# A change to a kernel

A Trainium2 kernel in raw Bass. Each change is traced through the code before it is run; then its result is given, and at the end why.

## The inputs

From the reference program:

~~~python
kernel_name = 'mk_sandwich_d2_jaxref_r8_d1d54d'
~~~

The reference program's inputs, by name, type and shape:

~~~text
L0_attn_x: float32 [2, 512, 512]
L0_attn_w_qkv: float32 [1536, 512]
L0_attn_w_o: float32 [512, 1024]
L0_attn_qc1_w: float32 [1024, 64, 3]
L0_attn_qc1_b: float32 [1024]
L0_attn_qc2_w: float32 [1024, 1024, 3]
L0_attn_qc2_b: float32 [1024]
L0_attn_kc1_w: float32 [256, 64, 3]
L0_attn_kc1_b: float32 [256]
L0_attn_kc2_w: float32 [256, 256, 3]
L0_attn_kc2_b: float32 [256]
L0_attn_key_temp: float32 [1]
L0_ffn_gate_w: int32 [1376, 512]
L0_ffn_gate_s: float32 [1376, 1]
L0_ffn_up_w: int32 [1376, 512]
L0_ffn_up_s: float32 [1376, 1]
L0_ffn_down_w: int32 [512, 1376]
L0_ffn_down_s: float32 [512, 1]
L1_attn_in_proj_w: float32 [18560, 512]
L1_attn_conv_w: float32 [10240, 1, 4]
L1_attn_conv_b: float32 [10240]
L1_attn_dt_bias: float32 [128]
L1_attn_A_log: float32 [128]
L1_attn_D: float32 [128]
L1_attn_norm_w: float32 [8192]
L1_attn_out_proj_w: float32 [512, 8192]
L1_ffn_up: float32 [16, 32, 128]
L1_ffn_down: float32 [16, 128, 32]
L1_ffn_perm: int32 [512]
~~~

## The kernel

This version passes the check below. Parts that the changes do not touch are left out, as marked.

~~~python
from contextlib import ExitStack
import concourse.bass as bass
from concourse import mybir
ALU = mybir.AluOpType
ACT = mybir.ActivationFunctionType
AX = mybir.AxisListType
F32 = mybir.dt.float32
F32R = mybir.dt.float32r
BF16 = mybir.dt.bfloat16
I32 = mybir.dt.int32
P = 128
B, S, D = 2, 512, 512
NT = B * S // P
ZB = S // P
KD = D // P
BANK = 512
LN_EPS = 1e-5
H0, KV0, HD = 16, 4, 64
LAT, KVD = H0 * HD, KV0 * HD
QT, KVT = LAT // P, KVD // P
TAPS = 3
PADT = TAPS - 1
HF = BANK // HD
# ... lines 24 to 41 left out
        self.ps = ctx.enter_context(nc.psum_tensor("ps", [P, 8, BANK], F32))
        self.x = keep("x", [P, NT, D])
        self.ident = keep("ident", [P, P])
        self.half = keep("half", [P, P])
# ... lines 46 to 50 left out
    def sem(self, name):
        self.sems.append(self.nc.alloc_semaphore(name))
        return self.sems[-1]
# ... lines 54 to 66 left out
def product(pe, out, terms):
    for n, (a_hi, a_lo, b_hi, b_lo) in enumerate(terms):
        pe.matmul(out, a_hi, b_hi, start=(n == 0), stop=False)
        pe.matmul(out, a_hi, b_lo, start=False, stop=False)
        last = pe.matmul(out, a_lo, b_hi, start=False, stop=(n == len(terms) - 1))
    return last
def norm_vector(dve, core, s, normed, x_loaded=None, low=None):
# ... lines 74 to 81 left out
    dve.tensor_scalar(core.vare[:, :], core.mv[:, :, 1], LN_EPS, None, ALU.add).then_inc(s.vare, 1)
    dve.wait_ge(s.rstd, 1)
    for t in range(NT):
        if t >= 2:
            dve.wait_ge(s.turned, t - 1)
        dve.tensor_scalar(normed[:, t % 2, :], core.x[:, t, :], core.mv[:, t, 0:1], core.rstd[:, t:t + 1],
                          ALU.subtract, ALU.mult).then_inc(s.normed, 1)
# ... lines 89 to 92 left out
def low_part(dve, core, s, t, low):
    high_of, low_of, low_done = low
    dve.wait_ge(s.xt, t + 1)
    dve.tensor_tensor(low_of(t), core.ps[:, t % 2, :].rearrange("p (k n) -> p k n", k=KD), high_of(t),
                      ALU.subtract).then_inc(low_done, 1)
def norm_pool(pool, core, s):
    pool.wait_ge(s.vare, 1)
    pool.tensor_tensor(core.rstd[:, :], core.vare[:, :], core.half[:, 0:NT], ALU.pow).then_inc(s.rstd, 1)
def norm_tensor(pe, core, s, normed, low_done=None):
# ... lines 102 to 109 left out
def norm_scalar(act, core, s, xt_of):
    for t in range(NT):
        act.wait_ge(s.turned, t + 1)
        act.activation(xt_of(t), core.ps[:, t % 2, :].rearrange("p (k n) -> p k n", k=KD), ACT.Copy).then_inc(s.xt, 1)
# ... lines 114 to 121 left out
def add_vector(dve, core, s, t, src, scaled):
    dve.bn_stats(core.stats[:, t, :], src).then_inc(s.stats, 1)
# ... lines 124 to 126 left out
    dve.tensor_scalar(core.vare[:, t:t + 1], core.mv[:, t, 1:2], LN_EPS, None, ALU.add).then_inc(s.vare, 1)
# ... lines 128 to 130 left out
    dve.tensor_scalar(scaled[:, t % 2, :], src, core.mv[:, t, 0:1], core.rstd[:, t:t + 1],
                      ALU.subtract, ALU.mult).then_inc(s.scaled, 1)
def add_pool(pool, core, s, t, scaled, at=None):
    at = t if at is None else at
    pool.wait_ge(s.vare, t + 1)
    pool.tensor_tensor(core.rstd[:, t:t + 1], core.vare[:, t:t + 1], core.half[:, 0:1], ALU.pow).then_inc(s.rstd, 1)
    pool.wait_ge(s.scaled, t + 1)
    pool.tensor_tensor(core.x[:, at, :], core.x[:, at, :], scaled[:, t % 2, :], ALU.add).then_inc(s.added, 1)
def attention(core, x_in, w_qkv, w_o, w_c1q, w_c1k, b_c1, w_c2q, w_c2k, b_c2q, b_c2k, key_temp,
# ... lines 140 to 146 stand in the diff
            return outer.enter_context(nc.sbuf_tensor(name, shape, dt))
        q_tok = keep("q_tok", [P, NT, H0, HD])
        k_tok = keep("k_tok", [P, NT, KV0, HD])
        v_tok = keep("v_tok", [P, NT, KVD])
        neg = keep("neg", [P, P])
        with ExitStack() as inner:
            def sb(name, shape, dt=F32):
                return inner.enter_context(nc.sbuf_tensor(name, shape, dt))
            q1 = sb("q1", [P, QT, B, 2, 1 + S // 2])
            k1 = sb("k1", [P, KVT, B, PADT + S])
            head_sum = sb("head_sum", [P, 2, B, S])
            w2 = sb("w2", [P, RAWS, TAPS, BANK])
            w2k = sb("w2k", [P, KVT, TAPS, KVD])
            sel = sb("sel", [P, BANK + KVD])
# ... lines 161 to 163 left out
            w1 = q_flat[:, XTN:XTN + NA * TAPS * P].rearrange("p (m t o) -> p m t o", m=NA, t=TAPS)
# ... lines 165 to 174 left out
            w2_loaded = [core.sem(f"a_w2_loaded{i}") for i in range(RAWS)]
# ... lines 176 to 189 left out
            with nc.Block() as blk:
                @blk.sync
                def _(sp):
                    sp.dma_start(core.ident[:, :], c_ident).then_inc(ident_loaded, 16)
                    for i in range(NT // 2):
                        sp.dma_start(x[:, 2 * i:2 * i + 2, :],
                                     x_in[2 * i * P:(2 * i + 2) * P, :].rearrange("(t p) d -> p t d", p=P)).then_inc(x_loaded[i], 16)
                    sp.dma_start(wqkv[:, :, :], w_qkv.rearrange("(k p) o -> p k o", p=P)).then_inc(wqkv_loaded, 16)
                    sp.dma_start(b1[:, :], b_c1).then_inc(b1_loaded, 16)
                    sp.dma_start(w1[:, 0:QT, :, :], w_c1q.rearrange("m p t o -> p m t o")).then_inc(w1_loaded, 16)
                    sp.dma_start(w1[:, QT:NA, :, :], w_c1k.rearrange("m p t o -> p m t o")).then_inc(w1_loaded, 16)
                    sp.dma_start(sel[:, :], c_sel).then_inc(small_loaded, 16)
                    for c in range(RAWS):
                        sp.dma_start(w2[:, c, :, :], w_c2q[0, :, c * TAPS:(c + 1) * TAPS, :]).then_inc(w2_loaded[c], 16)
# ... lines 204 to 206 left out
                def _(pool):
                    pool.memset(core.half[:, :], -0.5).then_inc(half_set, 1)
# ... lines 209 to 215 left out
                def _(dve):
                    norm_vector(dve, core, ln, normed, x_loaded)
                    for m in range(NA):
# ... lines 219 to 221 left out
                        src = pre[:, m % 2, :, PADT:]
                        if first:
                            dve.tensor_copy(acc, src).then_inc(summed, 1)
                        else:
                            dve.wait_ge(summed, m)
                            dve.tensor_tensor(acc, acc, src, ALU.add).then_inc(summed, 1)
# ... lines 228 to 231 left out
                def _(act):
                    norm_scalar(act, core, ln, lambda t: xt[:, :, t // ZB, 1 + (t % ZB) * P:1 + (t % ZB + 1) * P])
                    act.wait_ge(b1_loaded, 16)
                    def store_conv1(m):
                        for b in range(B):
                            act.wait_ge(c1_ready, 2 * m + b + 1)
                            if m < QT:
                                act.activation(q1[:, m, b, :, 1:], ps[:, 4 + b, :].rearrange("p (j e) -> p e j", e=2),
                                               ACT.Identity, bias=b1[:, m:m + 1]).then_inc(c1_done, 1)
                            else:
                                act.activation(k1[:, m - QT, b, PADT:], ps[:, 4 + b, :], ACT.Identity,
                                               bias=b1[:, m:m + 1]).then_inc(c1_done, 1)
                    for m in range(NA):
                        for b in range(B):
# ... lines 246 to 249 left out
                            act.activation(pre[:, m % 2, b, PADT:], ps[:, (2 * m + b) % 4, :], ACT.Copy).then_inc(pre_done, 1)
# ... lines 251 to 254 left out
                def _(pe):
# ... lines 256 to 260 left out
                    def conv1(m):
                        for b in range(B):
# ... lines 263 to 265 left out
                            for tap in range(TAPS):
                                last = pe.matmul(ps[:, 4 + b, :], w1[:, m, tap, :], pre[:, m % 2, b, tap:tap + S],
                                                 start=(tap == 0), stop=(tap == TAPS - 1))
# ... lines 269 to 293 left out
            early.close()
            cos = sb("cos", [P, 2, ZB, HD // 2])
            sin = sb("sin", [P, 2, ZB, HD // 2])
# ... lines 297 to 306 stand in the diff
            rot = sb("rot", [P, 4, HF, HD // 2])
            ss = sb("ss", [P, HF])
# ... lines 309 to 323 stand in the diff
            ss_done = core.sem("a_ss_done")
            ssc_done = core.sem("a_ssc_done")
            rn_done = core.sem("a_rn_done")
            rnt_done = core.sem("a_rnt_done")
            unit_done = core.sem("a_unit_done")
            rot_done = core.sem("a_rot_done")
# ... lines 330 to 364 stand in the diff
                        rope_q(2 * JT + 2 * j + e)
                rope_q(4 * JT)
            with nc.Block() as blk:
                @blk.sync
                def _(sp):
                    with nc.allow_non_contiguous_dma(reason="rope tables, once"):
                        for table, src in ((cos, c_cos), (sin, c_sin)):
                            sp.dma_start(table[:, 0, :, :], src.rearrange("(z p) j -> p z j", p=P)).then_inc(rope_loaded, 16)
                            sp.dma_start(table[:, 1, :, :].rearrange("p (z e) j -> p z (e j)", e=2),
                                         src.rearrange("(z p e) j -> p z (e j)", p=P, e=2)).then_inc(rope_loaded, 16)
                    sp.dma_start(bk[:, :], b_c2k.partition_broadcast(P)).then_inc(rope_loaded, 16)
                    sp.dma_start(bq[:, :], b_c2q.partition_broadcast(P)).then_inc(rope_loaded, 16)
                    sp.dma_start(temp[:, :], key_temp.partition_broadcast(P)).then_inc(rope_loaded, 16)
# ... lines 378 to 386 stand in the diff
                        else:
                            sp.dma_start(w2[:, r % RAWS, 0:TAPS:2, :], taps[:, 0:TAPS:2, :]).then_inc(w2_loaded[r % RAWS], 16)
                @blk.tensor
                def _(pe):
                    pe.wait_ge(small_loaded, 48)
                    for u in range(NK):
# ... lines 393 to 395 left out
                        dst = ps[:, u % 4, 0:KVD]
                        for c in range(KVT):
                            for tap in range(TAPS):
                                pe.matmul(dst, k1[:, c, b, z * P + tap:(z + 1) * P + tap], w2k[:, c, tap, :],
                                          start=(c == 0 and tap == 0), stop=False)
                        pe.matmul(dst, head_sum[:, 0, b, z * P:(z + 1) * P], sel[:, BANK:],
                                  start=False, stop=True).then_inc(c2_ready, 1)
# ... lines 403 to 426 stand in the diff
                                last.then_inc(pass_ready, 1)
                            if c == QT - 1 and closing:
                                for e in range(2):
                                    tokens = head_sum[:, 1, b, half * 2 * P + e:(half + 1) * 2 * P:2]
                                    last = pe.matmul(ps[:, 2 * j + e, :], tokens, sel[:, 0:BANK], start=False, stop=True)
                                last.then_inc(pass_ready, 1)
                    for r in range(NI - TAIL):
                        item(r, range(JT))
                    for j in range(JT):
                        for r in range(NI - TAIL, NI):
                            item(r, [j])
                @blk.vector
                def _(dve):
# ... lines 440 to 469 stand in the diff
                            for e in range(2):
                                dve.scalar_tensor_tensor(out=part(n, j, e), in0=part(n, j, e), scalar=0.5, in1=ps[:, 2 * j + e, :],
                                                         op0=ALU.mult, op1=ALU.add).then_inc(final_done, 1)
                    def first(u):
# ... lines 474 to 476 left out
                        dve.tensor_tensor(raw[:, u % 2, :, :].rearrange("p h d -> p (h d)"), ps[:, u % 4, 0:KVD], bk[:, :],
                                          ALU.add).then_inc(raw_done, 1)
                    def measure(u):
                        kind, n, t, e = units[u]
                        heads = KV0 if kind == "k" else HF
# ... lines 482 to 484 left out
                        dve.tensor_reduce(ss[:, 0:heads], sq[:, 0:heads, :], AX.X, ALU.add).then_inc(ss_done, 1)
# ... lines 486 to 488 left out
                        dve.tensor_scalar(ssc[:, 0:heads], ss[:, 0:heads], 1e-24, 1.0 if kind == "k" else float(HD),
                                          ALU.max, ALU.mult).then_inc(ssc_done, 1)
                    def scale(u):
                        kind, n, t, e = units[u]
                        heads = KV0 if kind == "k" else HF
                        dve.wait_ge(rn_done, u + 1)
                        if kind == "k":
                            dve.tensor_scalar(rnt[:, 0:heads], rn[:, 0:heads], temp[:, 0:1], None, ALU.mult).then_inc(rnt_done, 1)
                            dve.wait_ge(rnt_done, u + 1)
                            src, by = raw[:, u % 2, :, :], rnt
                        else:
                            src, by = q_tok[:, tile_of(t, e), n * HF:(n + 1) * HF, :], rn
                        if u >= 2:
                            dve.wait_ge(rot_done, 4 * (u - 1))
                        dve.tensor_tensor(unit[:, u % 2, 0:heads, :], src, by[:, 0:heads].unsqueeze(2).to_broadcast([P, heads, HD]),
                                          ALU.mult).then_inc(unit_done, 1)
                    def turn(u):
                        kind, n, t, e = units[u]
                        heads = KV0 if kind == "k" else HF
                        dst = k_tok[:, t, :, :] if kind == "k" else q_tok[:, tile_of(t, e), n * HF:(n + 1) * HF, :]
                        dve.wait_ge(rot_done, 4 * (u + 1))
                        dve.wait_ge(unit_done, u + 1)
                        for half, op in ((0, ALU.subtract), (1, ALU.add)):
                            dve.tensor_tensor(dst[:, :, half * HD // 2:(half + 1) * HD // 2], rot[:, 2 * half, 0:heads, :],
                                              rot[:, 2 * half + 1, 0:heads, :], op).then_inc(rope_done, 1)
                    def rope_k():
# ... lines 515 to 524 left out
                    def rope_q(v):
                        u = NK + v
                        if v < 4 * JT:
                            measure(u)
                        if v >= 1:
                            turn(u - 1)
                        if v < 4 * JT:
                            scale(u)
# ... lines 533 to 551 stand in the diff
                            heads, src = KV0, raw[:, u % 2, :, :]
                            act.wait_ge(raw_done, u + 1)
                        else:
                            heads, src = HF, q_tok[:, tile_of(t, e), n * HF:(n + 1) * HF, :]
                            act.wait_ge(final_done, u - NK + 1)
                        if u >= 1:
                            act.wait_ge(ss_done, u)
                        act.activation(sq[:, 0:heads, :], src, ACT.Square).then_inc(sq_done, 1)
                    def rope_k():
                        for u in range(NK):
                            square(u)
                        act.wait_ge(rope_loaded, 16 * 7)
                        act.activation(bq[:, :], bq[:, :], ACT.Copy, scale=2.0).then_inc(bias_twice, 1)
# ... lines 565 to 571 stand in the diff
                        p, n, c = pass_of(r)
# ... lines 573 to 590 stand in the diff
                        pool.wait_ge(ssc_done, u + 1)
                        if u >= 1:
                            pool.wait_ge(unit_done, u)
                        pool.tensor_tensor(rn[:, 0:heads], ssc[:, 0:heads], core.half[:, 0:heads], ALU.pow).then_inc(rn_done, 1)
# ... lines 595 to 597 left out
                        pair = unit[:, u % 2, 0:heads, :].rearrange("p h (j e) -> p h j e", e=2)
                        which, z = (0, t % ZB) if kind == "k" else (1, t % 2 * 2 + e)
# ... lines 600 to 603 left out
                    def rope_k():
# ... lines 605 to 607 left out
                    def rope_q(v):
                        if v < 4 * JT:
                            rope(NK + v)
                    schedule(prepare, rope_k, lambda p, j: None, rope_q)
        with ExitStack() as inner:
            def sb(name, shape, dt=F32):
                return inner.enter_context(nc.sbuf_tensor(name, shape, dt))
            GQ = H0 // KV0
            wo = sb("wo", [P, QT, D])
            k_twice = sb("k_twice", [P, NT, KV0, 2, HD])
            qt = sb("qt", [P, QT, B * S])
# ... lines 619 to 624 left out
            ot = q_tok[:, :, :, :].rearrange("p t h d -> p (t h d)").rearrange("p (f n) -> p f n", f=QT)
# ... lines 626 to 633 left out
            rsum_done = core.sem("a_rsum_done")
            prob_done = core.sem("a_prob_done")
            pt_ready = core.sem("a_pt_ready")
            pt_done = core.sem("a_pt_done")
# ... lines 638 to 644 stand in the diff
            NU = len(units)
            tiles_before = [0]
            for b, z, kv in units:
                tiles_before.append(tiles_before[-1] + z + 1)
            order = [b * ZB + z for b, z, kv in units if kv == 0]
            PV_BANK, OUT_BANK = 6, 7
            NW = QT // KV0
            LAG = 3
            with nc.Block() as blk:
# ... lines 654 to 660 stand in the diff
                        for j in range(TURNS):
                            n = t * TURNS + j
                            if n == TURNS - 1:
# ... lines 664 to 666 left out
                            for i in range(4):
                                if j < TURNS - 1:
                                    src = q_tok[:, t, 8 * j + 2 * i:8 * j + 2 * i + 2, :].rearrange("p h d -> p (h d)")
                                else:
                                    src = k_twice[:, t, i, :, :].rearrange("p e d -> p (e d)")
                                last = pe.transpose(ps[:, n % 4, i * P:(i + 1) * P], src, core.ident[:, :])
                            last.then_inc(turn_ready, 1)
                    pe.wait_ge(turn_done, NT * TURNS)
                    def scores(u):
                        b, z, kv = units[u]
                        wide = (z + 1) * P
                        for i in range(GQ):
                            h = kv * GQ + i
                            at = slice((h % 2) * HD, (h % 2 + 1) * HD)
# ... lines 681 to 706 left out
                    def project(n):
# ... lines 708 to 715 left out
                        for f in range(part * NW, (part + 1) * NW):
                            last = pe.matmul(ps[:, OUT_BANK, :], ot[:, f, t * P:(t + 1) * P], wo[:, f, :],
                                             start=(f == 0), stop=(f == QT - 1))
# ... lines 719 to 730 left out
                def _(act):
                    for t in range(NT):
                        for j in range(TURNS):
                            n = t * TURNS + j
                            at = t // 2 * 2 * P + t % 2
                            dst = qt[:, 4 * j:4 * j + 4, at:at + 2 * P - 1:2] if j < TURNS - 1 else kt[:, :, t * P:(t + 1) * P]
                            act.wait_ge(turn_ready, n + 1)
                            act.activation(dst, ps[:, n % 4, :].rearrange("p (i n) -> p i n", i=4), ACT.Copy).then_inc(turn_done, 1)
                    for u in range(NU + 1):
# ... lines 740 to 751 left out
                        if u >= 1:
                            for k in range(units[u - 1][1] + 1):
# ... lines 754 to 757 left out
                                act.activation(prob_t[:, (u - 1) % 2, k, :, :],
                                               ps[:, 4 + n % 2, :].rearrange("p (i n) -> p i n", i=GQ), ACT.Copy).then_inc(pt_done, 1)
                @blk.vector
                def _(dve):
                    def top(u, i):
# ... lines 763 to 766 left out
                        dve.tensor_tensor(own, own, neg[:, :], ALU.add).then_inc(masked, 1)
# ... lines 768 to 786 left out
                    def add(j):
# ... lines 788 to 792 left out
                    for u in range(NU + KV0 + LAG):
# ... lines 794 to 802 left out
                        if u >= KV0 + LAG and (u - KV0 - LAG) % KV0 == KV0 - 1:
                            add((u - KV0 - LAG) // KV0)
                @blk.gpsimd
                def _(pool):
                    for u in range(NU + KV0 + LAG):
                        if u < NU:
                            b, z, kv = units[u]
                            for i in range(GQ):
                                pool.wait_ge(rsum_done, u * GQ + i + 1)
                                p = prob[:, u % 2, i, 0:(z + 1) * P]
                                pool.tensor_tensor(p, p, rsum[:, u % 2, i:i + 1].to_broadcast([P, (z + 1) * P]),
# ... lines 814 to 821 stand in the diff
    with ExitStack() as inner:
        def sb(name, shape, dt=F32):
            return inner.enter_context(nc.sbuf_tensor(name, shape, dt))
        RING = 3
# ... lines 826 to 831 left out
        w_lo = sb("f_w_lo", [P, RING, 2, KD, P], F32R)
        wd_lo = sb("f_wd_lo", [P, FT, D], F32R)
        w_hi = sb("f_w_hi", [P, RING, 2, KD, P], F32R)
# ... lines 835 to 838 left out
        act_gate = sb("act_gate", [P, 2, BANK])
# ... lines 840 to 845 left out
        wd_loaded, scales_loaded, w_high, w_low, wd_high, wd_low = (core.sem("f_" + n) for n in (
            "wd_loaded", "scales_loaded", "w_high", "w_low", "wd_high", "wd_low"))
# ... lines 848 to 852 left out
        with nc.Block() as blk:
            @blk.sync
            def _(sp):
                def weights(f):
                    if f >= RING:
                        sp.wait_ge(up_ready, B * (f - RING + 1))
                    for i, src in enumerate((w_gate, w_up)):
                        sp.dma_start(w_int[:, f % RING, i, :, :], src[f]).then_inc(w_loaded[f % RING], 16)
                for f in range(RING):
                    weights(f)
                for v, src in ((sg, s_gate), (su, s_up), (sd, s_down.partition_broadcast(P))):
                    sp.dma_start(v[:, :], src).then_inc(scales_loaded, 16)
# ... lines 865 to 868 left out
            def _(dve):
                norm_vector(dve, core, ln, normed, low=(lambda t: xt_hi[:, :, t * P:(t + 1) * P].bitcast(F32),
                                                        lambda t: xt_lo[:, :, t * P:(t + 1) * P], xt_lo_done))
                def cut_weights(f):
                    dve.wait_ge(w_high, f + 1)
                    dve.tensor_tensor(w_lo[:, f % RING, :, :, :], w_int[:, f % RING, :, :, :],
                                      w_hi[:, f % RING, :, :, :].bitcast(F32), ALU.subtract).then_inc(w_low, 1)
                    dve.wait_ge(wd_high, f + 1)
                    dve.tensor_tensor(wd_lo[:, f, :], wd_int[:, f, :], wd_hi[:, f, :].bitcast(F32),
                                      ALU.subtract).then_inc(wd_low, 1)
# ... lines 879 to 889 left out
                def cut_low(t):
# ... lines 891 to 893 left out
                    dve.tensor_tensor(h_lo[:, t % 2, :, :], h[:, :, t * P:(t + 1) * P], h_hi[:, t % 2, :, :].bitcast(F32),
                                      ALU.subtract).then_inc(h_low, 1)
# ... lines 896 to 910 left out
            def _(act):
                def cut_high(f):
                    act.wait_ge(w_loaded[f % RING], 32 * (f // RING + 1))
                    act.activation(w_hi[:, f % RING, :, :, :], w_int[:, f % RING, :, :, :], ACT.Copy).then_inc(w_high, 1)
                    if f == 0:
                        act.wait_ge(wd_loaded, 16)
                    act.activation(wd_hi[:, f, :], wd_int[:, f, :], ACT.Copy).then_inc(wd_high, 1)
# ... lines 918 to 930 left out
                for t in range(NT):
# ... lines 932 to 934 left out
                    act.activation(h_hi[:, t % 2, :, :], h[:, :, t * P:(t + 1) * P], ACT.Copy).then_inc(h_high, 1)
            @blk.tensor
            def _(pe):
                norm_tensor(pe, core, ln, normed, xt_lo_done)
                pe.wait_ge(xt_lo_done, NT)
                for n in range(FT * B):
# ... lines 941 to 944 left out
                    if b == 0:
                        pe.wait_ge(w_low, f + 1)
                    cols = slice(b * S, (b + 1) * S)
# ... lines 948 to 960 left out
def state_space(core, w_conv_in, w_gate_in, w_dt, w_out1, chan_wb, dt_bias, a_log, norm_w, c_keep):
    nc, ps, x = core.nc, core.ps, core.x
# ... lines 963 to 967 left out
    with ExitStack() as outer:
# ... lines 969 to 975 left out
        with ExitStack() as inner:
            def sb(name, shape, dt=F32):
                return inner.enter_context(nc.sbuf_tensor(name, shape, dt))
# ... lines 979 to 1019 left out
            with nc.Block() as blk:
# ... lines 1021 to 1061 left out
                def _(pe):
# ... lines 1063 to 1065 left out
                    for b in range(B):
                        cols = slice(b * S, (b + 1) * S)
# ... lines 1068 to 1089 left out
                def _(dve):
# ... lines 1091 to 1093 left out
                    dve.tensor_tensor(wdt_lo[:, :, :], wdt[:, :, :], wdt_hi[:, :, :].bitcast(F32),
                                      ALU.subtract).then_inc(wdt_cut, 1)
# ... lines 1096 to 1098 left out
                    dve.tensor_scalar(den[:, :], e[:, :], 2.0, None, ALU.add).then_inc(sp_done, 1)
# ... lines 1100 to 1108 left out
                    for i, k in enumerate(range(TERMS - 1, 0, -1)):
                        dve.wait_ge(sp_done, 5 + i)
                        dve.scalar_tensor_tensor(out=poly[:, (i + 1) % 2, :], in0=poly[:, i % 2, :], scalar=1.0 / (2 * k + 1),
                                                 in1=s2[:, :], op0=ALU.add, op1=ALU.mult).then_inc(sp_done, 1)
                    at = (TERMS - 1) % 2
                    dve.wait_ge(sp_done, 4 + TERMS)
                    dve.scalar_tensor_tensor(out=den[:, :], in0=poly[:, at, :], scalar=1.0, in1=s1[:, :],
                                             op0=ALU.add, op1=ALU.mult).then_inc(sp_done, 1)
                    dve.tensor_scalar(rec[:, :], u[:, :], 0.0, None, ALU.max).then_inc(sp_done, 1)
                    dve.wait_ge(sp_done, 6 + TERMS)
                    dve.scalar_tensor_tensor(out=s2[:, :], in0=den[:, :], scalar=2.0, in1=rec[:, :],
                                             op0=ALU.mult, op1=ALU.add).then_inc(sp_done, 1)
# ... lines 1121 to 1127 left out
                    for t in range(NT):
                        dve.tensor_tensor_scan(cum_t[:, t * P:(t + 1) * P], ones[:, :], a_t[:, t * P:(t + 1) * P], 0.0,
                                               ALU.mult, ALU.add).then_inc(cum_done, 1)
# ... lines 1131 to 1139 left out
                    for i in range(2):
                        dve.wait_ge(turned, 5 + i)
                        dve.tensor_tensor(rest[:, i * BANK:(i + 1) * BANK].rearrange("p (t g i) -> p t g i", t=4, g=G1),
                                          ps[:, i, :].rearrange("p (t g i) -> p t g i", t=4, g=G1),
                                          scal[:, CUM, :, 4 * i:4 * i + 4, :].rearrange("p g t i -> p t g i"),
                                          ALU.subtract).then_inc(scal_done, 1)
# ... lines 1146 to 1149 left out
        with ExitStack() as inner:
            def sb(name, shape, dt=F32):
                return inner.enter_context(nc.sbuf_tensor(name, shape, dt))
            RING, MIXES, GATES, YS = 4, 6, 5, 3
# ... lines 1154 to 1208 left out
            def wait(eng, name, g, b, j):
                value = (g * B + b) * PER[name] + j
                if value > 0:
                    eng.wait_ge(s[name], value)
# ... lines 1213 to 1232 left out
            def cols(z):
                return slice(z * P, (z + 1) * P)
            def loads(sp, g, b, k):
# ... lines 1236 to 1240 left out
                def unit(n):
# ... lines 1242 to 1289 left out
            def on_tensor(pe, g, b, k):
# ... lines 1291 to 1329 left out
                def project(bb, i):
# ... lines 1331 to 1333 left out
                    for z in range(ZB):
                        if i == 0:
                            wait(pe, "acc_done", g, bb, z + 1 - ZB)
                        a_hi, a_lo = y_hi[:, i % 2, cols(z)], y_lo[:, i % 2, cols(z)]
# ... lines 1338 to 1404 left out
            def on_scalar(act, g, b, k):
                main = g < G1
                def cut_in(n):
                    act.wait_ge(win_loaded[n % RING], g * (16 * B * CT // RING) + 16 * (n // RING + 1))
                    act.activation(w_in_hi[:, n % RING, :, :], w_in_raw[:, n % RING, :, :], ACT.Copy).then_inc(s["win_high"], 1)
                def cut_gate(bb, i):
                    act.wait_ge(wg_loaded[i % RING], g * (16 * B * GT // RING) + 16 * (bb * GT // RING + i // RING + 1))
                    act.activation(w_g_hi[:, i % RING, :, :], w_g_raw[:, i % RING, :, :], ACT.Copy).then_inc(s["wg_high"], 1)
                def cut_out(f):
# ... lines 1414 to 1416 left out
                    act.activation(w_o_hi[:, f, :], w_o_raw[:, f, :], ACT.Copy, scale=nw[:, f:f + 1]).then_inc(s["wo_high"], 1)
# ... lines 1418 to 1450 left out
                def copy_bt():
                    wait(act, "bt_ready", g, b, 1)
                    act.activation(bt[:, :, :], ps[:, SPARE_C, :].rearrange("p (z n) -> p z n", z=ZB), ACT.Copy).then_inc(s["bt_done"], 1)
                def high(bb, i):
# ... lines 1455 to 1457 left out
                    act.activation(y_hi[:, i % 2, :], y[:, y_at(g, bb, i), :], ACT.Copy).then_inc(s["hi_done"], 1)
# ... lines 1459 to 1490 left out
            def on_vector(dve, g, b, k):
# ... lines 1492 to 1507 left out
                def mean(bb):
                    wait(dve, "sum_ready", g, bb, 1)
                    dve.tensor_scalar(mse[:, :], ps[:, SPARE_D, SUMS:SUMS + ZB], 1.0 / FG, RMS_EPS, ALU.mult, ALU.add).then_inc(s["mse_done"], 1)
# ... lines 1511 to 1523 left out
                def tap(bb, j, n):
# ... lines 1525 to 1530 left out
                    dve.scalar_tensor_tensor(out=to, in0=ps[:, j % 2, 0:S - back], scalar=chan[:, bb % B, j, K1 - 1 - back:K1 - back],
                                             in1=to, op0=ALU.mult, op1=ALU.add).then_inc(s["taps_done"], 1)
                def skip(bb, i):
# ... lines 1534 to 1537 left out
                    dve.scalar_tensor_tensor(out=y[:, y_at(g, bb, i), :], in0=feat[:, i % RING, :], scalar=chan[:, bb % B, i + 2, K1 + 1:K1 + 2],
                                             in1=ps[:, SPARE_D, :], op0=ALU.mult, op1=ALU.add).then_inc(s["skip_done"], 1)
                def carry(bb, i):
                    wait(dve, "st_ready", g, bb, i + 1)
                    wait(dve, "yo_ready", g, bb, i - 1)
                    dve.tensor_copy(state[:, i % 2, 0, :], ps[:, SPARE_C, cols(0)]).then_inc(s["state_first"], 1)
# ... lines 1544 to 1700 left out
        with ExitStack() as inner:
            x_old = inner.enter_context(nc.sbuf_tensor("s_x_old", [P, NT, D], F32))
            scaled = inner.enter_context(nc.sbuf_tensor("s_scaled", [P, NT, D], F32))
            x_back = core.sem("s_x_back")
# ... lines 1705 to 1734 left out
def head_mlp(core, w_up2, w_down2, perm, c_iota, out):
    nc, ps, x = core.nc, core.ps, core.x
    QH = P // DH2
    NB = B * KD
    with ExitStack() as inner:
        def sb(name, shape, dt=F32):
            return inner.enter_context(nc.sbuf_tensor(name, shape, dt))
# ... lines 1742 to 1774 left out
        with nc.Block() as blk:
# ... lines 1776 to 1791 left out
            def _(dve):
# ... lines 1793 to 1813 left out
                def low(t):
                    dve.wait_ge(ln.xt, t + 1)
                    cols = slice(t * P, (t + 1) * P)
# ... lines 1817 to 1990 left out
    for name, src, tiles in (("w_c1q", "L0_attn_qc1_w", QT), ("w_c1k", "L0_attn_kc1_w", KVT)):
# ... lines 1992 to 2048 left out
        core = Core(nc, ctx)
# ... lines 2050 to 2071 left out
~~~

## The check

Each version is built for the chip and then run in the instruction-level simulator with its race detector on. The run must end, and the outputs must be finite and agree with the reference within bounds. A version can fail by a data race, a semaphore race, a deadlock, NaN or inf, wrong values, a read of memory that it has not written, or a refusal by the build. The simulator fills memory that was never written with NaN and refuses most reads of bytes that still belong to an earlier tile.

## Change 1, to the kernel above

~~~diff
--- before.py
+++ after.py
@@ -140,7 +140,7 @@
               c_ident, c_neg, c_sel, c_cos, c_sin):
     nc, ps, x = core.nc, core.ps, core.x
     NA = QT + KVT
-    RAWS, WS, PAIRS, JT = 2, 3, S // 2, NT // 2
+    RAWS, WS, PAIRS, JT = 3, 3, S // 2, NT // 2
     NI = 4 * QT
     with ExitStack() as outer:
         def keep(name, shape, dt=F32):
@@ -297,10 +297,10 @@
             bq = sb("bq", [P, LAT])
             bk = sb("bk", [P, KVD])
             temp = sb("temp", [P, 1])
-            t_hi = sb("t_hi", [P, WS, 2, B, PAIRS], F32R)
-            t_lo = sb("t_lo", [P, WS, 2, B, PAIRS], F32R)
-            w_hi = sb("w_hi", [P, WS, 2, BANK], F32R)
-            w_lo = sb("w_lo", [P, WS, 2, BANK], F32R)
+            tx = sb("tx", [P, WS, 2, B, PAIRS])
+            mixed = sb("mixed", [P, WS, 2, BANK])
+            ends = sb("ends", [P, 2, BANK])
+            sums = sb("sums", [P, 2, BANK])
             raw = sb("raw", [P, 2, KV0, HD])
             sq = sb("sq", [P, HF, HD])
             unit = sb("unit", [P, 2, HF, HD])
@@ -309,15 +309,11 @@
             ssc = sb("ssc", [P, HF])
             rn = sb("rn", [P, HF])
             rnt = sb("rnt", [P, HF])
-            x_flat = x[:, :, :].rearrange("p t d -> p (t d)")
-            ends = x_flat[:, 0:2 * BANK].rearrange("p (i n) -> p i n", i=2)
-            mixed = x_flat[:, 2 * BANK:6 * BANK].rearrange("p (i k n) -> p i k n", i=2, k=2)
-            t_raw = x_flat[:, 6 * BANK:8 * BANK].rearrange("p (k b n) -> p k b n", k=2, b=B)
             rope_loaded = core.sem("a_rope_loaded")
             bias_twice = core.sem("a_bias_twice")
-            ends_done, mixed_done, w_high, w_low, t_one, t_two, t_high, t_low, item_done, pass_ready, early_done, part_done, final_done = (
-                core.sem("a_" + name) for name in ("ends_done", "mixed_done", "w_high", "w_low", "t_one", "t_two", "t_high", "t_low",
-                                                   "item_done", "pass_ready", "early_done", "part_done", "final_done"))
+            ends_done, mixed_done, t_one, t_two, item_done, pass_ready, early_done, part_done, final_done = (
+                core.sem("a_" + name) for name in ("ends_done", "mixed_done", "t_one", "t_two", "item_done", "pass_ready",
+                                                   "early_done", "part_done", "final_done"))
             c2_ready = core.sem("a_c2_ready")
             raw_done = core.sem("a_raw_done")
             sq_done = core.sem("a_sq_done")
@@ -330,35 +326,36 @@
             rope_done = core.sem("a_rope_done")
             NK = NT
             units = [("k", 0, t, 0) for t in range(NT)] + [("q", n, j, e) for n in range(2) for j in range(JT) for e in range(2)]
-            INNER = 2 * QT
             def inner_item(r):
-                return r < INNER
+                return r // QT % 2 == 0
+            def inner_before(r):
+                return r // (2 * QT) * QT + min(r % (2 * QT), QT)
             def tile_of(j, e):
                 return j // 2 * ZB + j % 2 * 2 + e
             def part(n, j, e):
                 return q_tok[:, tile_of(j, e), n * HF:(n + 1) * HF, :].rearrange("p h d -> p (h d)")
             def pass_of(r):
-                return r // QT, r // QT % 2, r % QT
+                return r // QT, r // QT // 2, r % QT
             def wait_pass(eng, p, j):
-                if p < 2 and j == JT - 1:
+                if p % 2 == 0 and j == JT - 1:
                     eng.wait_ge(item_done, (p + 1) * QT)
                 else:
-                    eng.wait_ge(pass_ready, (JT - 1) * min(p, 2) + JT * max(p - 2, 0) + j + 1)
+                    eng.wait_ge(pass_ready, (JT - 1) * ((p + 1) // 2) + JT * (p // 2) + j + 1)
             START = 2
-            ROPE_AT = 3 * QT + 2
+            ROPE_AT = 2 * QT + 2
             TAIL = WS
             def schedule(prepare, rope_k, evict, rope_q):
                 for r in range(START):
                     prepare(r)
                 rope_k()
-                for r in range(START, ROPE_AT + 2 * JT):
+                for r in range(START, NI + 2):
                     if r < NI:
                         prepare(r)
                     if r % QT == 1 and QT < r < NI:
                         for j in range(JT):
                             evict(r // QT - 1, j)
-                    if r >= ROPE_AT:
-                        rope_q(r - ROPE_AT)
+                    if r >= ROPE_AT and r % 2 == 0:
+                        rope_q((r - ROPE_AT) // 2)
                 for j in range(JT):
                     evict(3, j)
                     for e in range(2):
@@ -378,9 +375,9 @@
                     for r in range(RAWS, NI):
                         p, n, c = pass_of(r)
                         if inner_item(r - RAWS):
-                            sp.wait_ge(mixed_done, 2 * (r - RAWS + 1))
+                            sp.wait_ge(mixed_done, 2 * inner_before(r - RAWS + 1))
                         else:
-                            sp.wait_ge(w_low, r - RAWS + 1)
+                            sp.wait_ge(item_done, r - RAWS + 1)
                         taps = w_c2q[n, :, c * TAPS:(c + 1) * TAPS, :]
                         if inner_item(r):
                             sp.dma_start(w2[:, r % RAWS, :, :], taps).then_inc(w2_loaded[r % RAWS], 16)
@@ -403,24 +400,24 @@
                     def item(r, tiles):
                         p, n, c = pass_of(r)
                         closing = not inner_item(r)
-                        pe.wait_ge(w_low, r + 1)
-                        pe.wait_ge(t_low, r + 1)
+                        pe.wait_ge(t_one, r + 1)
+                        pe.wait_ge(t_two, r + 1)
+                        if closing:
+                            pe.wait_ge(w2_loaded[r % RAWS], 16 * (r // RAWS + 1))
+                        else:
+                            pe.wait_ge(mixed_done, 2 * inner_before(r + 1))
                         for j in tiles:
                             b, half = divmod(j, 2)
-                            cols = slice(half * P, (half + 1) * P)
                             if c == 0 and p == 0 and j == 0:
                                 pe.wait_ge(raw_done, NK)
-                            if c == 0 and 1 <= p <= 2:
-                                pe.wait_ge(part_done, 2 * (JT * (p - 1) + j + 1))
-                            if c == 0 and p == 3:
+                            if c == 0 and closing:
+                                pe.wait_ge(part_done, 2 * (JT * n + j + 1))
+                            if c == 0 and p == 2:
                                 pe.wait_ge(final_done, 2 * (j + 1))
                             for kind in range(2):
-                                dst = ps[:, 2 * j + kind, :]
-                                a_hi, a_lo = t_hi[:, r % WS, kind, b, cols], t_lo[:, r % WS, kind, b, cols]
-                                pe.matmul(dst, a_hi, w_hi[:, r % WS, kind, :], start=(c == 0), stop=False)
-                                pe.matmul(dst, a_hi, w_lo[:, r % WS, kind, :], start=False, stop=False)
-                                last = pe.matmul(dst, a_lo, w_hi[:, r % WS, kind, :], start=False,
-                                                 stop=(c == QT - 1 and not closing))
+                                taps = w2[:, r % RAWS, 2 * kind, :] if closing else mixed[:, r % WS, kind, :]
+                                last = pe.matmul(ps[:, 2 * j + kind, :], tx[:, r % WS, kind, b, half * P:(half + 1) * P], taps,
+                                                 start=(c == 0), stop=(c == QT - 1 and not closing))
                             if j == JT - 1:
                                 last.then_inc(item_done, 1)
                             elif c == QT - 1 and not closing:
@@ -440,30 +437,23 @@
                     def prepare(r):
                         p, n, c = pass_of(r)
                         even, odd = q1[:, c, :, 0, :], q1[:, c, :, 1, :]
-                        if r >= 1:
-                            dve.wait_ge(t_low, r)
+                        if r >= WS:
+                            dve.wait_ge(item_done, r - WS + 1)
                         if inner_item(r):
-                            dve.tensor_tensor(t_raw[:, 0, :, :], odd[:, :, 0:PAIRS], even[:, :, 1:], ALU.add).then_inc(t_one, 1)
-                            dve.wait_ge(ends_done, r + 1)
-                            if r >= 2:
-                                dve.wait_ge(w_low, r - 1)
+                            dve.tensor_tensor(tx[:, r % WS, 0, :, :], odd[:, :, 0:PAIRS], even[:, :, 1:], ALU.add).then_inc(t_one, 1)
+                            dve.wait_ge(ends_done, inner_before(r + 1))
                             for kind, op in ((0, ALU.add), (1, ALU.subtract)):
-                                dve.tensor_tensor(mixed[:, r % 2, kind, :], ends[:, r % 2, :], w2[:, r % RAWS, 1, :],
+                                dve.tensor_tensor(mixed[:, r % WS, kind, :], ends[:, r % 2, :], w2[:, r % RAWS, 1, :],
                                                   op).then_inc(mixed_done, 1)
-                            src = mixed[:, r % 2, :, :]
                         else:
-                            dve.tensor_tensor(t_raw[:, 0, :, :], even[:, :, 0:PAIRS], even[:, :, 1:], ALU.subtract).then_inc(t_one, 1)
-                            src = w2[:, r % RAWS, 0:TAPS:2, :]
-                        dve.wait_ge(w_high, r + 1)
-                        dve.tensor_tensor(w_lo[:, r % WS, :, :], src, w_hi[:, r % WS, :, :].bitcast(F32),
-                                          ALU.subtract).then_inc(w_low, 1)
+                            dve.tensor_tensor(tx[:, r % WS, 0, :, :], even[:, :, 0:PAIRS], even[:, :, 1:], ALU.subtract).then_inc(t_one, 1)
                     def evict(p, j):
-                        n = p % 2
+                        n = p // 2
                         wait_pass(dve, p, j)
-                        if p < 2:
-                            both = unit[:, j % 2, :, :].rearrange("p h d -> p (h d)")
+                        if p % 2 == 0:
+                            both = sums[:, j % 2, :]
                             dve.tensor_tensor(both, ps[:, 2 * j, :], bq[:, n * BANK:(n + 1) * BANK], ALU.add).then_inc(early_done, 1)
-                            dve.wait_ge(early_done, JT * p + j + 1)
+                            dve.wait_ge(early_done, JT * n + j + 1)
                             dve.tensor_tensor(part(n, j, 0), both, ps[:, 2 * j + 1, :], ALU.add).then_inc(part_done, 1)
                             dve.tensor_tensor(part(n, j, 1), both, ps[:, 2 * j + 1, :], ALU.subtract).then_inc(part_done, 1)
                         else:
@@ -533,19 +523,6 @@
                     schedule(prepare, rope_k, evict, rope_q)
                 @blk.scalar
                 def _(act):
-                    def prepare(r):
-                        p, n, c = pass_of(r)
-                        if r >= WS:
-                            act.wait_ge(item_done, r - WS + 1)
-                        act.wait_ge(t_one, r + 1)
-                        act.wait_ge(t_two, r + 1)
-                        act.activation(t_hi[:, r % WS, :, :, :], t_raw[:, :, :, :], ACT.Copy).then_inc(t_high, 1)
-                        if inner_item(r):
-                            act.wait_ge(mixed_done, 2 * (r + 1))
-                            act.activation(w_hi[:, r % WS, :, :], mixed[:, r % 2, :, :], ACT.Copy).then_inc(w_high, 1)
-                        else:
-                            act.wait_ge(w2_loaded[r % RAWS], 16 * (r // RAWS + 1))
-                            act.activation(w_hi[:, r % WS, :, :], w2[:, r % RAWS, 0:TAPS:2, :], ACT.Copy).then_inc(w_high, 1)
                     def square(u):
                         kind, n, t, e = units[u]
                         if kind == "k":
@@ -565,7 +542,7 @@
                     def rope_q(v):
                         if v < 4 * JT:
                             square(NK + v)
-                    schedule(prepare, rope_k, lambda p, j: None, rope_q)
+                    schedule(lambda r: None, rope_k, lambda p, j: None, rope_q)
                 @blk.gpsimd
                 def _(pool):
                     def prepare(r):
@@ -573,18 +550,15 @@
                         even, odd = q1[:, c, :, 0, :], q1[:, c, :, 1, :]
                         if inner_item(r):
                             pool.wait_ge(w2_loaded[r % RAWS], 16 * (r // RAWS + 1))
-                            if r >= 2:
-                                pool.wait_ge(mixed_done, 2 * (r - 1))
+                            if inner_before(r) >= 2:
+                                pool.wait_ge(mixed_done, 2 * inner_before(r) - 2)
                             pool.tensor_tensor(ends[:, r % 2, :], w2[:, r % RAWS, 0, :], w2[:, r % RAWS, 2, :], ALU.add).then_inc(ends_done, 1)
-                        if r >= 1:
-                            pool.wait_ge(t_low, r)
+                        if r >= WS:
+                            pool.wait_ge(item_done, r - WS + 1)
                         if inner_item(r):
-                            pool.tensor_tensor(t_raw[:, 1, :, :], even[:, :, 1:], odd[:, :, 0:PAIRS], ALU.subtract).then_inc(t_two, 1)
+                            pool.tensor_tensor(tx[:, r % WS, 1, :, :], even[:, :, 1:], odd[:, :, 0:PAIRS], ALU.subtract).then_inc(t_two, 1)
                         else:
-                            pool.tensor_tensor(t_raw[:, 1, :, :], odd[:, :, 1:], odd[:, :, 0:PAIRS], ALU.subtract).then_inc(t_two, 1)
-                        pool.wait_ge(t_high, r + 1)
-                        pool.tensor_tensor(t_lo[:, r % WS, :, :, :], t_raw[:, :, :, :], t_hi[:, r % WS, :, :, :].bitcast(F32),
-                                           ALU.subtract).then_inc(t_low, 1)
+                            pool.tensor_tensor(tx[:, r % WS, 1, :, :], odd[:, :, 1:], odd[:, :, 0:PAIRS], ALU.subtract).then_inc(t_two, 1)
                     def rope(u):
                         kind, n, t, e = units[u]
                         heads = KV0 if kind == "k" else HF
@@ -638,7 +612,6 @@
             pv_ready = core.sem("a_pv_ready")
             ot_done = core.sem("a_ot_done")
             wo_ready = core.sem("a_wo_ready")
-            x_back = core.sem("a_x_back")
             ad = AddSems(core, "a_add")
             TURNS = (QT + KV0) // 4
             units = [(b, z, kv) for b in range(B) for z in reversed(range(ZB)) for kv in range(KV0)]
@@ -654,7 +627,6 @@
                 @blk.sync
                 def _(sp):
                     sp.dma_start(wo[:, :, :], w_o.rearrange("(k p) o -> p k o", p=P)).then_inc(wo_loaded, 16)
-                    sp.dma_start(x[:, :, :], x_in.rearrange("(t p) d -> p t d", p=P)).then_inc(x_back, 16)
                 @blk.tensor
                 def _(pe):
                     for t in range(NT):
@@ -814,8 +786,6 @@
                                                    ALU.mult).then_inc(prob_done, 1)
                         if u >= KV0 + LAG and (u - KV0 - LAG) % KV0 == KV0 - 1:
                             j = (u - KV0 - LAG) // KV0
-                            if j == 0:
-                                pool.wait_ge(x_back, 16)
                             add_pool(pool, core, ad, j, scaled, order[j])
 def feed_forward(core, w_gate, w_up, w_down, s_gate, s_up, s_down):
     nc, ps, x = core.nc, core.ps, core.x
~~~

### Trace

1. The hunks, in order.
 - H1: `RAWS` 2 to 3, which widens `w2` and adds one `w2_loaded` semaphore.
 - H2: `t_hi`, `t_lo`, `w_hi`, `w_lo` (F32R) go; `tx`, `mixed`, `ends`, `sums` (F32) come.
 - H3: the views on `x` (`ends`, `mixed`, `t_raw`) go, with semaphores `w_high`, `w_low`, `t_high`, `t_low`.
 - H4: pass order, `inner_before`, `pass_of`, `wait_pass`, `ROPE_AT`, `schedule`.
 - H5: the `sp` waits before a `w2` reload.
 - H6: PE `item`: two fp32 matmuls per tile instead of six, with new waits on banks 0 to 7.
 - H7: DVE `prepare` and `evict`.
 - H8, H9: ACT loses `prepare`.
 - H10: Pool `prepare`.
 - H11 to H13: `x_back`, its DMA and its wait go.

2. H1 and H2, space. Per partition, the four old buffers took 4 × 12288 = 49152 bytes. The new ones take 12288 + 12288 + 4096 + 4096 = 32768. `w2` grows by 3·512·4 = 6144. The second block therefore shrinks by 10240 bytes. The first block only grows: core about 17.8 K, outer 49664, inner 32896 + 8224 + 8192 + 18432 + 6144 + 3072 = 76960. The early buffers, by the shapes in use (a QKV weight of 24576, `pre` about 8224), bring it near 177 K. The Trainium skill's SBUF page gives about 208 KiB usable. The early declarations are left out, but some 35 K of room remains.

3. H1, first loads. `for c in range(RAWS)` loads `w_c2q[0, :, c * TAPS...]` for c = 0, 1, 2, and new `pass_of` gives r = 0, 1, 2 as n = 0, c = r. The slot data match. The list `w2_loaded` is also built from `RAWS`.

4. H4, pass numbering. QT = 8, NI = 32. Items 0-7 are inner n=0, 8-15 closing n=0, 16-23 inner n=1, 24-31 closing n=1. `inner_before(r)` gives 0 at 0, 8 at 8, 8 at 16, 13 at 21, 16 at 24 and 16 at 32, which is the number of inner items below r.
 Does `wait_pass` count correctly? An inner pass emits 3 `pass_ready` (j = 3 takes the `elif` away and raises `item_done`), a closing pass emits 4. For p = 1: 3 + j + 1. For p = 2: 3 + 4 + j + 1, with j = 3 using `item_done` 24. For p = 3: 6 + 4 + j + 1. All agree with the emission order.

5. H4, the rope schedule. `range(2, 34)` with `r >= 18 and r % 2 == 0` gives r = 18, 20, ..., 32, so v = 0..7. The tail calls 8..15 and then 16. No unit is dropped. Unit v = 0 needs `final_done` 1, raised in `evict(1, 0)`, which DVE runs at r = 17. The order holds on DVE, ACT and Pool, since all three use the same `schedule`.

6. H5, slot reuse of `w2`. For r = 3, item 0 is inner: wait `mixed_done` 2. The second `mixed` write of item 0 follows `dve.wait_ge(ends_done, ...)`, so both Pool's read of taps 0 and 2 and DVE's read of tap 1 are over. For r = 11, item 8 is closing: wait `item_done` 9, after PE's last read of slot 2. For r = 19, item 16: `mixed_done` 2·9 = 18, correct. For r = 31, `item_done` 29: items 0..28 precede the tail, so the tail's slots 2, 0, 1 (items 29, 30, 31) can all be loaded.
 Load counts: item 16 in slot 1 waits 16·6 = 96, and loads 1, 4, 7, 10, 13, 16 make six. The next load on that slot is issued only after consumers of the previous one, so a wait never sees a mix of two DMAs.

7. H7 and H10, slot reuse of `tx` and `mixed`. Both producers wait `item_done, r - WS + 1`. At r = 3 that is 1, so item 0 is finished on PE. `item_done` is attached to the j = 3, kind = 1 matmul, and the TensorE page states that matmuls complete in program order, so all reads of slot r%3 are over. At r = 31 the value is 29, met before the tail. `mixed[r % WS]` at r = 16 reuses a slot of an item at most 7, covered by 14.
 Does `ends` race? Its slot is r % 2, and inner index k has the same parity because k is r in the first inner pass and r - 8 in the second, and 8 is even. Pool waits `2 * inner_before(r) - 2` = 2(k-1), so item k-2 was consumed. This closes.

8. H6, PE operands. An inner item waits `t_one`, `t_two` and `mixed_done` 2·`inner_before(r+1)`; r = 16 gives 18, the two writes of the ninth inner item. A closing item waits `w2_loaded` itself and reads taps 0 and 2, which are the ones its DMA wrote. Both operands are plain F32, with a 128-column stationary and 512-column moving side, one bank of output. `head_sum` by `sel[:, 0:BANK]` in the same chain already has that form. Full fp32 products replace a split, so accuracy does not fall.
 Algebra: inner sums `tx0·(a+b)` and `tx1·(a-b)`, with `both` ± and 0.5, are the former formula; closing taps use 2·kind = 0, 2. It agrees, and n now selects `bq`, `part` and taps consistently.

9. H6, PSUM reuse. Item 0 waits `raw_done` NK for the K units in banks 0-3. p = 1, c = 0 waits `part_done` 2(j+1); p = 3 waits 2(4+j+1); p = 2 waits `final_done` 2(j+1). Each covers both banks 2j and 2j+1, because `part_done` follows the `early_done` wait after the read of 2j. `final` reads `part`, which PE's `part_done` wait put before `pass_ready`.

10. H7, `sums` instead of `unit`. Now `evict(2)` at r = 25 falls between `rope_q(3)` at r = 24 and `rope_q(4)`, so unit slots may be live. `sums` is separate, and `early_done` waits JT·n + j + 1 = 5..8 for n = 1, correct. `part(1, ...)` touches columns 8-15 of heads while rope rewrites heads 0-7.

11. Is there a cycle? DVE at r = 9 prepares 9 (`item_done` 7), then `evict(0)` needs item 7, already prepared; PE item 8 waits for that evict. `sp` at r = 11 waits for item 8, and loads for 8-10 need only `mixed` of 5-7. At r = 17, `prepare(17)` needs load 17, which needs item 14, which needs only `evict(0)`. At r = 18 Pool's `rope` needs DVE's `measure` at r = 18, whose `prepare(18)` needs Pool's `prepare(18)`, issued before the rope. At r = 25 `item_done` 23 needs `evict(1)`, done. The tail needs 29. No cycle appears.

12. H8 and H9. ACT keeps `square`, `bq` doubling and the rope waits; none of its waits names a removed semaphore. H11 to H13: `x` is no longer overwritten in the middle block, so `core.x` still holds the first block's load when `add_pool` reads it, and the reload is redundant. The printed text has no other use of `x_flat` or `t_raw`.

13. Nothing found stands as a fault. The riskiest new access is PE reading `w2[:, r % RAWS, 2 * kind, :]` directly while `sp` refills that slot; `sp.wait_ge(item_done, r - RAWS + 1)` closes it, with `RAWS` = `TAIL` = 3 keeping the tail free of deadlock. The forecast is that the version passes, with small doubt left for omitted lines.

Verdict before the run: it passes the check (chance of passing: 90 in 100).

### Result

The version passed the check. It also gave the right result on a Trainium2 chip.

## Why change 1 passed

A near version failed with a data race:

~~~text
RaceCondition: Single-core race (core 0)
WRITE(unit) without proper synchronization with prior op READ(unit) which is Pool instruction #111, but this WRITE is only synchronized with Pool instructions through #108.
Prior Instruction I-1957 :  PL TensorTensor out=[dt.float32@rot_set+512:[[1024, 128], [1, 256]]] in=[dt.float32@unit_set+512:[[1024, 128], [2, 256]], dt.float32@sin_set+224:[[256, 128], [0, 8], [1, 32]]] op=AluOpType.mult  update:S[a_rot_done]++1
[cut]
~~~

From that version to this one:

~~~diff
--- before.py
+++ after.py
@@ -301,4 +301,5 @@
             mixed = sb("mixed", [P, WS, 2, BANK])
             ends = sb("ends", [P, 2, BANK])
+            sums = sb("sums", [P, 2, BANK])
             raw = sb("raw", [P, 2, KV0, HD])
             sq = sb("sq", [P, HF, HD])
@@ -451,5 +452,5 @@
                         wait_pass(dve, p, j)
                         if p % 2 == 0:
-                            both = unit[:, j % 2, :, :].rearrange("p h d -> p (h d)")
+                            both = sums[:, j % 2, :]
                             dve.tensor_tensor(both, ps[:, 2 * j, :], bq[:, n * BANK:(n + 1) * BANK], ALU.add).then_inc(early_done, 1)
                             dve.wait_ge(early_done, JT * n + j + 1)
~~~

The fragile place is the scratch for `both` in the DVE's `evict`. Under the new pass order `evict(2, j)` runs at r = 25, between `rope_q(3)` at r = 24 and `rope_q(4)` at r = 26. At that point the DVE has issued `turn` for unit 10, which waits `rot_done` 44, and `scale` for unit 11, which waits `rn_done` 12. Pool may still be reading unit 11 from `unit` slot 1; the wait for `rot_done` 48 comes only with `turn(11)` in `rope_q(4)`.

The near version wrote `both` to `unit[:, j % 2, :, :]`, so `evict(2, 1)` wrote slot 1. The message fits: the read is at `unit_set+512` (slot 1), `sin_set+224` is `which` 1, z 3, which is unit 11, and `rot_set+512` is the third of its four products. Being ordered only through #108 fits the `rn_done` wait (likely; the message does not print the write's instruction).

Here `sums[:, j % 2, :]` holds `both`, and only the DVE touches it. The kernel before the change used `unit` safely because its two scratch evictions ran at r = 9 and 17, before `ROPE_AT` = 26.

The deciding rule comes from the code and the message; the Trainium skill's overview also says engines synchronize only through semaphores. `wait_pass` and `early_done` order the DVE against PE and itself, not against Pool's reads of unit 11.

The trace in hindsight. The forecast was right. Step 10 decided it: it placed `evict(2)` at r = 25 between `rope_q(3)` and `rope_q(4)`, said the unit slots may be live, and closed on `sums` being separate. The near version's message confirms that for slot 1. Step 13 named the direct read of `w2` as the riskiest access instead, though its closing wait also holds. Step 2 estimated the early buffers, whose declarations are left out; the build's acceptance settles that space doubt. The simulator run met no cycle and the values agreed, which settles steps 8 and 11 for this version, and the chip run also gave the right result.

To carry over. When a change reorders passes, recheck every scratch that borrows another stage's buffer: find which of that stage's reads can still be open at the new time, and which semaphore wait orders the writer after them.
